# A change to a kernel

A Trainium2 kernel in raw Bass. Each change is traced through the code before it is run; then its result is given, and at the end why.

## The inputs

From the reference program:

~~~python
kernel_name = 'mk_adaln_ffn_d2_seqx_r4_7b47c7'
~~~

The reference program's inputs, by name, type and shape:

~~~text
x: float32 [16, 256, 256]
fside_16xSxS_0: float32 [16, 256, 256]
cond_64: float32 [16, 64]
mask_BxS_bk0: bool [16, 256]
L0_cond_g_in: float32 [256]
L0_cond_null_attn_bias: float32 [16]
L0_cond_Wq: float32 [256, 1024]
L0_cond_Wkv: float32 [256, 128]
L0_cond_Wo: float32 [1024, 256]
L0_cond_g_out: float32 [256]
L0_ffn_router_w: float32 [8, 256]
L0_ffn_W1: float32 [8, 256, 1024]
L0_ffn_b1: float32 [8, 1024]
L0_ffn_W2: float32 [8, 1024, 256]
L0_ffn_b2: float32 [8, 256]
L1_cond_wt: float32 [8, 256]
L1_cond_wg: float32 [8, 64]
L1_cond_w_gate: float32 [8, 256, 128]
L1_cond_w_up: float32 [8, 256, 128]
L1_cond_w_down: float32 [8, 128, 256]
L1_cond_sw_gate: float32 [256, 256]
L1_cond_sw_up: float32 [256, 256]
L1_cond_sw_down: float32 [256, 256]
L1_ffn_gate_w: float32 [8, 256]
L1_ffn_gate_b: float32 [8]
L1_ffn_expert_w: float32 [8, 256, 256]
L1_ffn_expert_b: float32 [8, 256]
~~~

## The kernel

This version passes the check below. Parts that the changes do not touch are left out, as marked.

~~~python
import numpy as np
def kernel_body(
    nc, x, side, cond_t, null_kv, mask, g_in, null_bias, wq, wkv, wo, router_t,
    w1, b1, w2, b2, wt_t, wg_t, moe_gate, moe_up, moe_down, sw_gate, sw_up, sw_down,
    gate_w_t, gate_b, expert_w_t, expert_b, g_out, out,
):
    from contextlib import ExitStack
    import concourse.bass as bass
    from concourse import mybir
    F32 = mybir.dt.float32
    BF16 = mybir.dt.bfloat16
    F16 = mybir.dt.float16
# ... lines 13 to 18 left out
    B, S, D = 16, 256, 256
    KD = D // P
    NB = S // P
# ... lines 22 to 30 left out
    QL = S // 4
# ... lines 32 to 46 left out
    RT = 3
# ... lines 48 to 51 left out
    with ctx:
        def sb(name, shape, dt=F32):
            return ctx.enter_context(nc.sbuf_tensor(name, shape, dt))
        def sem(name):
            return ctx.enter_context(nc.semaphore(name))
        psum = ctx.enter_context(nc.psum_tensor("psum", [P, 8, 512], F32))
# ... lines 58 to 61 left out
        class Arena:
            def __init__(self, base):
                self.base, self.at = base, 0
            def take(self, *shape, rows=P):
                n = int(np.prod(shape))
                ap = self.base[0:rows, self.at:self.at + n]
# ... lines 68 to 76 left out
        before = sb("before", [P, P])
# ... lines 78 to 127 left out
        mask_u8 = A.take(B * S // 4, rows=1).bitcast(U8)
# ... lines 129 to 193 left out
        pos_i = sb("pos_i", [P, NC], I32)
# ... lines 195 to 290 left out
        wg_s = V.take(E1, rows=64)
        cond_s = V.take(B, rows=64)
# ... lines 293 to 307 left out
        NU = NC // 2
        N = Arena(arena)
        p_s = N.take(NC, D)
        yg = [N.take(D) for _ in range(NU)]
# ... lines 312 to 324 left out
        yk = [N.take(2 * NB, D) for _ in range(RT)]
# ... lines 326 to 372 left out
        pos_k_i = sb("pos_k_i", [P, NC, 2], I32)
# ... lines 374 to 382 left out
        y2_dram = nc.dram_tensor("y2_sorted", [TILES2 * P, D], F32, kind="Internal").ap()
# ... lines 384 to 423 left out
        last_ps = sem("last_ps")
        at_done = sem("at_done")
        o_ps = sem("o_ps")
        o_ev = sem("o_ev")
        dch = sem("dch")
        ovar = sem("ovar")
        osd = sem("osd")
        hnorm = sem("hnorm")
        h_ps = sem("h_ps")
        h_ev = sem("h_ev")
        h_st = [sem(f"h_st{k}") for k in range(4)]
        lg_ps = sem("lg_ps")
        lsub = sem("lsub")
        lexp = sem("lexp")
        cpart = sem("cpart")
        csum = sem("csum")
        tie_in = sem("tie_in")
        tie_ps = sem("tie_ps")
        onehot = sem("onehot")
        tab_ps = sem("tab_ps")
        tab_ps2 = sem("tab_ps2")
        onehot2 = sem("onehot2")
        table = sem("table")
        got = [sem(f"got{k}") for k in range(2)]
        g_ps = sem("g_ps")
        g_ev = sem("g_ev")
        up_ps = sem("up_ps")
        up_ev = sem("up_ev")
        t_ps = sem("t_ps")
        t_eva = sem("t_eva")
        t_evd = sem("t_evd")
        dn_ps = sem("dn_ps")
        dn_ev = sem("dn_ev")
        y_st = [sem(f"y_st{k}") for k in range(2)]
        cgc = sem("cgc")
        cg_ps = sem("cg_ps")
        a_add = sem("a_add")
        a_x1 = sem("a_x1")
        a_t = sem("a_t")
        a_tc = sem("a_tc")
        a_gu = sem("a_gu")
        a_lk = sem("a_lk")
        a_lkd = sem("a_lkd")
        a_md = sem("a_md")
        a_lg = sem("a_lg")
        a_d = sem("a_d")
        a_dc = sem("a_dc")
        tie_in2 = sem("tie_in2")
        tie_ps2 = sem("tie_ps2")
        c_g = sem("c_g")
        c_gc = sem("c_gc")
        c_up = sem("c_up")
        c_lk = sem("c_lk")
        c_lkd = sem("c_lkd")
        c_md = sem("c_md")
        c_mt = sem("c_mt")
        c_mtc = sem("c_mtc")
        c_dn = sem("c_dn")
        c_yc = sem("c_yc")
        d_z1 = sem("d_z1")
        d_z = sem("d_z")
        d_zt = sem("d_zt")
        d_ztc = sem("d_ztc")
        d_keep = sem("d_keep")
        d_lg = sem("d_lg")
        d_ch = sem("d_ch")
        d_sub = sem("d_sub")
        d_exp = sem("d_exp")
        d_ok = sem("d_ok")
        d_e = sem("d_e")
        d_ge = sem("d_ge")
        d_r1 = sem("d_r1")
        d_res = sem("d_res")
        d_all = sem("d_all")
        f_r = sem("f_r")
        ld_x2 = [sem(f"ld_x2{k}") for k in range(4)]
        a_got = [sem(f"a_got{k}") for k in range(4)]
# ... lines 501 to 507 stand in the diff
        ld_vg = sem("ld_vg")
        null_got = sem("null_got")
        nch = sem("nch")
        l_sub, l_e, l_p, l_t, l_tc, l_pv = simmed, exped, normed, turned, pt_ev, pv
        l_ac, l_oc, l_ht, l_htc, l_lg, late_qk = at_ev, o_ev, h_ps, h_ev, lg_ps, scores
        lt_ps, lt_ev, l_in, l_out, l_rows, l_beat, l_won, l_rep = cpart, csum, tie_in, tie_ps, recip, at_done, last_ps, v_ps
        def hold(eng, s, value):
            eng.wait_ge(s, value)
            eng.sem_inc(held)
        NSETUP = 8
        NGSETUP = 6
        NCONST = 10
        NGCONST = 7
        NLD = 10
        def branch(eng):
            eng.wait_ge(early, 2)
            return eng.value_load(early_i[0:1, 0:1], min_val=0, max_val=1) == 1
        S_FREE, T_FREE, PV_FREE = 2, 2, 2
        def more_gates(eng):
            eng.wait_ge(d_all, 1)
            return eng.value_load(many_i[0:1, 0:1], min_val=0, max_val=1) == 1
        eb_in = sem("eb_in")
        eb_ok = sem("eb_ok")
        eb_set = sem("eb_set")
        NEB = 3
        NLD2 = 6
        NLDG = 5
        NLD3 = 3
        NCH = 10
        block = ctx.enter_context(nc.Block())
        SH_X, SH_T, SH_G = 4, 10, 12
        SH_L = 6
        def unit(v):
            c = 4 * v if v < NU // 2 else 4 * (v - NU // 2) + 1
            return slice(c, c + NB + 1, NB), (c, c + NB)
        NULL_UNITS = {11: (0, 1), 12: (2, 3), 13: (4, 5), 14: (6, 7)}
        UNIT_CHUNKS = [c for v in range(NU) for c in unit(v)[1]]
        def up_bank(b):
            return 4 if isinstance(b, int) and b >= SH_G else 1
        def late_shared(s):
            return range(SH_G, SH_G + 2) if s == 0 else range(SH_G + 1 + s, min(SH_G + 2 + s, B))
        def shared_products(eng, b, u):
            for q in range(NSH):
                hold(eng, a_lk, 3 * (2 * b + q + 1))
                eng.tensor_tensor(leak[q], gu[q][:, 0:S], leak[q], ALU.subtract).then_inc(a_lkd, 1)
                hold(eng, a_lkd, 2 * b + q + 1)
                eng.tensor_tensor(mid[u][q], leak[q], gu[q][:, S:], ALU.mult).then_inc(a_md, 1)
        @block.sync
        def _(sp):
            for s in h_st + y_st:
                sp.sem_inc(s, 16)
            xr = x.rearrange("(c p) d -> p c d", p=P)
            late_x = x.rearrange("(c t s) d -> t s c d", t=2, s=S)
            late_side = side.rearrange("(j t) q k -> t q j k", t=2)
            def load_x():
                for u in range(4):
                    cs = slice(u * NC // 4, (u + 1) * NC // 4)
                    sp.dma_start(x2[:, cs, :], xr[:, cs, :]).then_inc(ld_x2[u], 16)
            def load_shared():
                for dst, src in (
                    (wt_s, wt_t.rearrange("(k p) e -> p k e", p=P)),
                    (sg_s, sw_gate.rearrange("(k p) m -> p k m", p=P)), (su_s, sw_up.rearrange("(k p) m -> p k m", p=P)),
                    (md_s[:, E1:, :], sw_down.rearrange("(k p) d -> p k d", p=P)),
                    (wg_s, wg_t), (cond_s, cond_t),
                ):
                    sp.dma_start(dst, src).then_inc(ld_v, 16)
            sp.dma_start(mask_u8, mask).then_inc(ld_mask, 16)
            for t in range(2):
                sp.dma_start(x_l[t * QL:(t + 1) * QL, :, :], late_x[t, KEY0:S, :, :]).then_inc(ld_x[0], 16)
            for dst, src in (
                (gin[:, :], g_in), (wkv_r, wkv.rearrange("(k p) n -> p k n", p=P)),
                (wq_s, wq.rearrange("(k p) n -> p k n", p=P)), (nb_bc[:, :], null_bias.partition_broadcast(P)),
                (nk_col[0:DH, :], null_kv[0:1, :].rearrange("a d -> d a")),
                (nk_col[DH:P, :], null_kv[0:1, :].rearrange("a d -> d a")),
                (nv_col[0:DH, :], null_kv[1:2, :].rearrange("a d -> d a")),
                (nv_col[DH:P, :], null_kv[1:2, :].rearrange("a d -> d a")),
                (gout[:, :], g_out), (router[:, :, :], router_t.rearrange("(k p) e -> p k e", p=P)),
# ... lines 585 to 604 left out
            with sp.Else():
                for t in range(2):
                    rows = slice(t * QL, (t + 1) * QL)
                    sp.dma_start(bias_l[rows, :, 0:QL], late_side[t, KEY0:S, :, KEY0:S]).then_inc(ld_bias, 16)
# ... lines 609 to 631 left out
            def store_tiles(tiles, rows, late):
                def store_tile(i, u):
                    sp.wait_ge(dn_ev, i + 1 + 2)
                    sp.dma_start(rows[bass.ds(i * P, P), :], y_s[u]).then_inc(y_st[u], 16)
# ... lines 636 to 648 left out
            with sp.If(general):
                store_tiles(TILES, y_dram, False)
                for v in range(NU // 2):
# ... lines 652 to 655 left out
            for v in range(NU // 2, NU):
# ... lines 657 to 671 left out
            with sp.Fori(0, TILES2 // RT) as r:
                for u in range(RT):
                    sp.wait_ge(c_yc, RT * r + u + 1)
                    sp.dma_start(y2_dram[bass.ds((RT * r + u) * P, P), :], c_y[u]).then_inc(c_st[u], 16)
# ... lines 676 to 691 left out
        def _(pool):
# ... lines 693 to 712 left out
                hold(pool, turned, g + 1)
                if s == 0:
                    hold(pool, last_ps, b + 1)
                src, dst, ri = pr[:, s % NPR, :], pn[:, s % NPN, :], rinv[:, s % NPR, :]
                pool.tensor_tensor(p_last[:, :, s % 2, s // 2], src[:, P:SW:S + 1], ri, ALU.mult)
                pool.tensor_scalar(dst[:, 0:W0], src[:, 0:W0], ri[:, 0:1], None, ALU.mult)
                pool.tensor_scalar(dst[:, W0:SW], src[:, W0:SW], ri[:, 1:2], None, ALU.mult).then_inc(normed, 1)
            with pool.If(general):
                pool.sem_inc(normed, NPR)
                pool.memset(e_first[0:1, :], 0.0).then_inc(gconst, 1)
                pool.memset(xn_t[:, :, 0:1], 0.0).then_inc(gconst, 1)
                pool.memset(v_last, 0.0).then_inc(gconst, 1)
                pool.wait_ge(gconst, 3)
                pool.memset(e_first[0:1, 0:1], 1.0).then_inc(gconst, 1)
                pool.memset(slot[:, :], 1.0).then_inc(slots, 1)
                pool.iota(token_i[:, :], [[P, NC]], base=0, channel_multiplier=1).then_inc(slots, 1)
                pool.memset(reserved[:, :], 0.0).then_inc(slots, 2)
                pool.wait_ge(ld_bias, 48)
                for c0 in (1, W0 + 1 + P):
                    pool.affine_select(out=bias[:, :, c0:c0 + P], in_=bias[:, :, c0:c0 + P], compare_op=ALU.is_ge, fill=-BIG,
                                       base=0, pattern=[[0, H], [-1, P]], channel_multiplier=1).then_inc(gconst, 1)
                pool.wait_ge(gsetup, NGSETUP)
                pool.sem_inc(gconst, 1)
                with pool.Fori(0, B) as b:
                    for s in range(H):
                        norm_head(b, s)
            with pool.Else():
                pool.wait_ge(ld_bias, 64)
                pool.wait_ge(const, NCONST)
                for t in range(2):
                    if t:
                        pool.wait_ge(gconst, 1)
                    rows = bias_l[t * QL:(t + 1) * QL, :, 0:QL]
                    pool.affine_select(out=rows, in_=rows, compare_op=ALU.is_ge, fill=-BIG, base=0,
                                       pattern=[[0, NPAIR], [-1, QL]], channel_multiplier=1).then_inc(gconst, 1)
                pool.wait_ge(gconst, 2)
                pool.iota(token_i[:, 0:NTW], [[P, NTW]], base=1, channel_multiplier=1).then_inc(slots, 1)
                pool.wait_ge(slots, 1)
                for t in range(2):
                    pool.iota(seq_i[t * QL:(t + 1) * QL, :], [[2 * KEY0, NTW]], base=(t + 1) * KEY0, channel_multiplier=0).then_inc(slots, 1)
                pool.wait_ge(slots, 3)
                pool.iota(row_i[:, :], [[KEY0, B]], base=-CAPACITY, channel_multiplier=1).then_inc(slots, 1)
                pool.wait_ge(gsetup, 5)
                for t in range(2):
                    pool.tensor_copy(bias_p[t][:, :, QL], bias_l[:, :, QL]).then_inc(slots, 1)
                pool.wait_ge(slots, 6)
                def masked_bias(c, first):
                    for t in range(2):
                        if not first:
                            hold(pool, l_sub, 2 * c - 1 + t)
                        pool.tensor_tensor(bias_p[t][:, :, 0:QL], bias_l[:, :, 0:QL],
                                           pen_l[:, bass.ds(2 * c + t, 1), :].broadcast_to([P, NPAIR, QL]), ALU.add).then_inc(l_bp, 1)
                masked_bias(0, True)
                with pool.Fori(1, NTW) as c:
                    masked_bias(c, False)
            def gather_rows(dst, rows, idx, done):
                pool.indirect_dma_start(dst, None, rows, bass.IndirectOffsetOnAxis(ap=idx, axis=0)).then_inc(done, 16)
            def gathers(tiles, rows, late):
                for i in range(tiles):
                    pool.wait_ge(g_ps, i + 1)
                    gather_rows(gath[i % 2], rows, row_tok[:, i:i + 1], got[i % 2])
                    if late and i == min(NULL_UNITS):
                        for u in range(2):
                            pool.wait_ge(y_st[u], 16 * (E0 // 2) + 16)
                        for k in range(2):
                            gather_rows(y_null[:, k, :], y_late[0:E0 * P, :], null_i[:, k:k + 1], null_got)
                pool.wait_ge(y_st[0], 16 * ((tiles + 1) // 2) + 16)
                pool.wait_ge(y_st[1], 16 * (tiles // 2) + 16)
            pool.wait_ge(table, 1)
            with pool.If(general):
                for u in range(4):
                    pool.wait_ge(h_st[u], 16 * (NC // 4) + 16)
                gathers(TILES, h_dram, False)
            with pool.Else():
                pool.wait_ge(l_hs, 32)
                gathers(TILES_L, h_late, True)
            def expert_rows(rows, first):
                for i in range(first, NC):
# ... lines 791 to 797 stand in the diff
                expert_rows(y_late, NU)
            pool.wait_ge(a_md, NSH * SH_X)
            with pool.Fori(SH_X // 2, SH_T // 2) as r:
                for u in range(2):
                    shared_products(pool, 2 * r + u, u)
            pool.wait_ge(table, 2)
            for u in range(2):
                pool.wait_ge(a_st[u], 16 * (B // 2))
# ... lines 806 to 811 stand in the diff
            for b in range(SH_T, SH_G):
                shared_products(pool, b, b % 2)
            for i in range(RT, TILES2):
                choice_rows(i)
            for u in range(RT):
                pool.wait_ge(c_st[u], 16 * (TILES2 // RT))
# ... lines 818 to 826 stand in the diff
            b_s, b_t, b_pv, b_a, b_b = bank[0:2], bank[2:4], bank[4:6], bank[6], bank[7]
            def project_x(b, first):
                pe.wait_ge(xnorm, b + 1)
                if not first:
                    pe.wait_ge(o_ev, b)
                for k in range(KD):
                    for n in range(NB):
                        mm = pe.transpose(b_a[:, k * S + n * P:k * S + (n + 1) * P], xn[:, n, k * P:(k + 1) * P], ident[:, :])
                mm.then_inc(x_ps, 1)
                pe.wait_ge(x_ev, b + 1)
                if not first:
                    pe.wait_ge(v_ev, b)
                for k in range(KD):
                    mm = pe.matmul(b_b[:, 0:S], wk_s[:, k, :], xn_t[:, k, 1:1 + S], start=k == 0, stop=k == KD - 1)
                mm.then_inc(k_ps, 1)
                for j in range(4):
                    bk = (b_a, b_b)[j % 2]
                    if j == 1:
                        pe.wait_ge(k_ev, b + 1)
                    if j >= 2:
                        pe.wait_ge(q_ev, 4 * b + j - 1)
                    for i in range(2):
                        for k in range(KD):
                            c = (2 * j + i) * P
                            mm = pe.matmul(bk[:, i * S:(i + 1) * S], wq_s[:, k, c:c + P], xn_t[:, k, 1:1 + S],
                                           start=k == 0, stop=k == KD - 1)
                    mm.then_inc(q_ps, 1)
            def project_v(b):
                pe.wait_ge(q_ev, 4 * b + 4)
                for n in range(NB):
                    o = b_b[:, S + n * DH:S + (n + 1) * DH]
                    for k in range(KD):
                        pe.matmul(o, xn_t[:, k, n * P:(n + 1) * P], wv_s[:, k, :], start=k == 0, stop=n == 1 and k == KD - 1)
                    if n == 0:
                        pe.matmul(o, e_first[0:1, :], null_v[0:1, :], start=False, stop=True)
                for n in range(NB):
                    o = b_b[96:P, S + P + n * DH:S + P + (n + 1) * DH]
                    for k in range(KD):
                        mm = pe.matmul(o, xn_t[:, k, 97 + n * P:129 + n * P], wv_s[:, k, :], start=k == 0, stop=k == KD - 1)
                mm.then_inc(v_ps, 1)
            def qk(b, s):
                g, bk = b * H + s, b_s[s % 2]
                half = slice(DH * (s % 2), DH * (s % 2) + DH)
                if s == 0:
                    pe.wait_ge(q_ev, 4 * b + 4)
                    pe.wait_ge(k_ev, b + 1)
                hold(pe, simmed, g + 1)
                pe.matmul(bk[:, 0:SW], ones_bf[0:1, :], penalty[0:1, bass.ds(b, 1), :].rearrange("p a c -> p (a c)"),
                          start=True, stop=False)
                for c0, w, n in ((0, W0, 0), (W0, W1C, 1)):
                    mm = pe.matmul(bk[:, c0:c0 + w], q_t[half, s // 2, n * P:(n + 1) * P], k_t[half, 0:w],
                                   start=False, stop=n == NB - 1)
                mm.then_inc(scores, 1)
            def turn(b, s):
                g, bk = b * H + s, b_t[s % 2]
                pe.wait_ge(normed, g + 1 + NPR)
                pe.wait_ge(pt_ev, g + 1)
                for n, c0 in enumerate((0, W0, W0 + P)):
                    mm = pe.transpose(bk[:, n * P:(n + 1) * P], pn[:, s % NPN, c0:c0 + P], ident[:, :])
                mm.then_inc(turned, 1)
            def weigh(b, s):
                g, j = b * H + s, s // 2
                pe.wait_ge(pt_ev, g + 1 + T_FREE)
                if s == 0:
                    pe.wait_ge(v_ev, b + 1)
                if s % 4 == 0:
                    pe.wait_ge(at_ev, 4 * b + s // 4 + 1)
                o = b_pv[(s // 4) % 2][DH * (s % 2):DH * (s % 2) + DH, (j % 2) * S:(j % 2) * S + S]
                pe.matmul(o, v_s[:, 0, :], p_t[:, s % NPT, 0:S], start=True, stop=False)
                pe.matmul(o[:, P:S], v_s[:, 1, :], p_t[:, s % NPT, S:S + P], start=False, stop=True).then_inc(pv, 1)
            def last_keys(b):
                pe.wait_ge(normed, (b + 1) * H + NPR)
                pe.wait_ge(pt_ev, (b + 1) * H - 1 + T_FREE)
                for n in range(NB):
                    for hf in range(2):
                        mm = pe.matmul(b_t[0][DH * hf:DH * hf + DH, n * NPAIR:(n + 1) * NPAIR], v_last[96:P, n, :],
                                       p_last[96:P, n, hf, :], start=True, stop=True)
                mm.then_inc(last_ps, 1)
# ... lines 905 to 972 left out
            def attend_late(c, first, last):
# ... lines 974 to 976 left out
                if not first:
# ... lines 978 to 985 left out
                if not first:
# ... lines 987 to 995 left out
                if not last:
                    if not first:
# ... lines 998 to 1053 left out
            def rows_in(i, u, turn_no):
                hold(pe, got[u], 16 * turn_no + 16)
# ... lines 1056 to 1083 left out
            def experts(tiles):
                def tile(i, v, turn_no, e_down, e_up):
                    rows_in(i, (1 + v) % 2, turn_no)
# ... lines 1087 to 1195 left out
            def shared_up(b, q, first):
                if not first:
# ... lines 1198 to 1234 left out
            for v in range(NU):
                if v + 1 < NU:
# ... lines 1237 to 1259 left out
            def choice_in(i, u, turn_no):
                hold(pe, c_got[u], 16 * turn_no + 16)
# ... lines 1262 to 1285 left out
            def choice_step(i, u, turn_no, e_down, e_up):
                static = isinstance(i, int)
                down, up = not static or 4 <= i, not static or 1 <= i < TILES2 + 1
                if not static or i < TILES2:
                    choice_in(i, u, turn_no)
# ... lines 1291 to 1337 left out
            def gated_step(b, u):
                static = isinstance(b, int)
                front, back, v = not static or b < B, not static or b >= 2, (u - 2) % RT
                if back:
# ... lines 1342 to 1345 left out
                if back:
# ... lines 1347 to 1349 left out
                if back:
# ... lines 1351 to 1365 left out
            def every_expert(b, first):
                pe.wait_ge(d_keep, B + b + 1)
                for e in range(E2):
                    if not first or e >= 2:
# ... lines 1370 to 1381 left out
        def _(act):
# ... lines 1383 to 1406 left out
            def attend_late(c, first, last):
                if not first:
# ... lines 1409 to 1419 left out
                if not first:
# ... lines 1421 to 1538 left out
            for v in range(NU):
                if v + 1 < NU:
# ... lines 1541 to 1549 left out
            def choice_step(i, u, turn_no):
# ... lines 1551 to 1554 left out
                if not static or 4 <= i:
                    w = (u - 4) % RT
                    if not static or i - 4 >= RT:
                        hold(act, c_st[w], 16 * (turn_no - (2 if u == 0 else 1)))
# ... lines 1559 to 1587 left out
            def gated_step(b, u):
                static = isinstance(b, int)
                front, back = not static or b < B, not static or b >= 2
                if front:
                    copy_z(b, u)
                if back:
# ... lines 1594 to 1596 left out
                if back:
# ... lines 1598 to 1610 left out
            def every_expert(b, first):
                if not first:
                    act.wait_ge(d_e, 2 * B + E2 * b)
                act.copy(z_t[0], p_s[:, bass.ds(b * NB, NB), :]).then_inc(d_keep, 1)
                for e in range(E2):
                    act.wait_ge(d_e, 2 * B + E2 * b + e + 1)
                    if not first or e >= 2:
# ... lines 1618 to 1625 left out
        def _(dve):
# ... lines 1627 to 1668 left out
            def normalise_x(b, first):
                if not first:
# ... lines 1671 to 1728 left out
            def attend_late(c, first, last):
# ... lines 1730 to 1755 left out
                if not first:
# ... lines 1757 to 1815 left out
            def general_routing():
# ... lines 1817 to 1902 left out
                link(dve.tensor_copy(pos_i[:, :], pos))
                link(dve.tensor_scalar(hi_i[:, :], pos_i[:, :], 7, None, ALU.logical_shift_right))
# ... lines 1905 to 1932 left out
            def late_routing():
                b9, b8 = [P, NTW + 1, E0], [P, NTW, E0]
                rows = psum[:, 0:2, :].rearrange("p a f -> p (a f)")
# ... lines 1936 to 1970 left out
                for m in range(NTW):
                    key, own, later = key_l[:, m:m + 1], slice(m * P, (m + 1) * P), slice((m + 1) * P, NTW * P)
                    dve.tensor_scalar(beats[m][:, 0:(m + 1) * P], rows[:, 0:(m + 1) * P], key, None, ALU.is_lt)
                    if m < NTW - 1:
                        dve.tensor_scalar(beats[m][:, later], rows[:, later], key, None, ALU.is_le)
                    dve.scalar_tensor_tensor(tied[m], rows[:, own], key, before[:, :], ALU.is_equal, ALU.mult).then_inc(l_beat, 1)
# ... lines 1977 to 2032 left out
                odd = pos_i[:, :].rearrange("p (c t n) -> p c t n", t=2, n=NB)[:, :, :, NB - 1]
# ... lines 2034 to 2063 left out
            def add_bias(i, u, e, turn_no):
                dve.wait_ge(dn_ps, i + 1)
                dve.wait_ge(y_st[u], 16 * turn_no + 16)
# ... lines 2067 to 2075 left out
            def null_unit(v):
                add_null_e(2 * v)
                add_null_e(2 * v + 1)
                add_null_0(2 * v)
                add_null_0(2 * v + 1)
            def experts(tiles, late):
                scale_rows(0)
                dve.wait_ge(ld_b, 32)
                with dve.Fori(0, E0 // 2 if late else (tiles - 1) // 2) as r:
                    for v in range(2):
                        i = 1 + 2 * r + v
                        scale_rows(i)
                        add_bias(i - 1, v, relu_half(i - 1), r)
                if late:
                    for i in range(E0 + 1, tiles - 1):
                        scale_rows(i)
                        e = relu_half(i - 1)
                        if i == min(NULL_UNITS):
                            dve.wait_ge(null_got, 32)
                            for u in range(4):
                                dve.wait_ge(ld_x2[u], 16)
                        for v in NULL_UNITS.get(i, ()):
                            null_unit(v)
                        add_bias(i - 1, (i - 1) % 2, e, (i - 1) // 2)
                if tiles % 2 == 0:
                    scale_rows(tiles - 1)
                    add_bias(tiles - 2, 0, relu_half(tiles - 2), tiles // 2 - 1)
                add_bias(tiles - 1, (tiles - 1) % 2, relu_half(tiles - 1), (tiles - 1) // 2)
                dve.wait_ge(y_st[0], 16 * ((tiles + 1) // 2) + 16)
            general = branch(dve)
            with dve.If(general):
                dve.sem_inc(simmed, S_FREE)
                dve.sem_inc(pt_ev, T_FREE)
                dve.sem_inc(at_ev, PV_FREE)
                general_setup()
                normalise_x(0, True)
                copy_v(0)
                with dve.Fori(0, B - 1) as b:
                    attend(b, True)
                attend(B - 1, False)
                dve.wait_ge(o_ev, B + 1)
                for c in range(NC):
                    i = dve.bn_stats(xstat[:, c, :], tokens[:, c, :])
                i.then_inc(gch0, 1)
                dve.wait_ge(gch0, 3)
                for c in range(NC):
                    i = dve.bn_aggr(omv[:, c, :], xstat[:, c, :])
                i.then_inc(ovar, 1)
                dve.wait_ge(osd, 1)
                dve.reciprocal(r_rstd, r_rstd).then_inc(gch0, 1)
                dve.wait_ge(gch0, 4)
                dve.wait_ge(o_ev, B + 1)
                with dve.Fori(0, NC // 4) as r:
                    for u in range(4):
                        c = 4 * r + u
                        dve.wait_ge(h_ps, c + 1)
                        dve.wait_ge(h_st[u], 16 * r + 16)
                        dve.tensor_scalar(h_n[u], tokens[:, bass.ds(c, 1), :].rearrange("p a d -> p (a d)"),
                                          omv[:, bass.ds(c, 1), 0], r_rstd[:, bass.ds(c, 1)], ALU.subtract, ALU.mult).then_inc(hnorm, 1)
                dve.wait_ge(lg_ps, NC + 2)
                dve.tensor_copy(lg, bank[7][:, 0:NC * E0].rearrange("p (c e) -> p c e", e=E0)).then_inc(gch0, 1)
                dve.wait_ge(gch0, 5)
                general_routing()
                all_steps = steps[0]
                experts(TILES, False)
            with dve.Else():
                steps[0] = 0
                late_attention()
                late_routing()
                assert steps[0] <= all_steps
                dve.sem_inc(dch, all_steps - steps[0])
                steps[0] = all_steps
                experts(TILES_L, True)
            def place_weights():
                dve.wait_ge(ld_v, 16 * NLD2)
                bo = [64, B, E1]
                dve.tensor_tensor(cgo[0:64], cond_s.unsqueeze(2).broadcast_to(bo), wg_s.unsqueeze(1).broadcast_to(bo), ALU.mult).then_inc(cgc, 1)
                dve.wait_ge(cg_ps, 1)
# ... lines 2154 to 2161 stand in the diff
                    shared_products(dve, b, b % 2)
                    for i in range(NU + 4 * b, NU + 4 * b + 4):
                        add_rows(i, first)
            with dve.If(general):
                for u in range(4):
                    dve.wait_ge(ld_x2[u], 16)
                for i in range(NU):
                    add_rows(i, 0)
                place_weights()
                rows_and_products(0)
            with dve.Else():
                place_weights()
                rows_and_products(NU)
            dve.wait_ge(a_lg, B)
            dve.wait_ge(cgc, 2)
            b4 = [P, B, NB, E1]
            link(dve.tensor_tensor(glog.rearrange("p (b n) e -> p b n e", b=B),
                                   bank[7][:, 0:NC * E1].rearrange("p (b n e) -> p b n e", b=B, n=NB),
                                   cg.unsqueeze(2).broadcast_to(b4), ALU.add))
            link(dve.tensor_reduce(gnm, glog, AXX, ALU.max))
            dve.tensor_tensor(gex, glog, gnm.unsqueeze(2).broadcast_to(bc), ALU.subtract).then_inc(lsub, 1)
            dve.tensor_scalar(tok_h, token2_i[:, :], float(-T // 2), None, ALU.add)
            dve.memset(seg2, 1.0)
            dve.wait_ge(lexp, 2)
            link(dve.tensor_reduce(gsum, gex, AXX, ALU.add))
            link(dve.memset(seg2[:, :, 0:1], 0.0))
            link(dve.reciprocal(gsum, gsum))
            link(dve.tensor_tensor(glog, gex, gsum.unsqueeze(2).broadcast_to(bc), ALU.mult))
            rev_c = rev8[:, :].unsqueeze(1).broadcast_to(bc)
            rev_e = rev8[:, :].unsqueeze(2).broadcast_to(bt)
            for m, oh_k in ((m1, oh1), (m2, oh2)):
                link(dve.tensor_reduce(m, glog, AXX, ALU.max))
                link(dve.tensor_tensor(ghit, glog, m.unsqueeze(2).broadcast_to(bc), ALU.is_equal))
                link(dve.tensor_tensor(ghit, ghit, rev_c, ALU.mult))
                link(dve.tensor_reduce(gtop, ghit, AXX, ALU.max))
                link(dve.tensor_tensor(oh_k, gtop.unsqueeze(1).broadcast_to(bt), rev_e, ALU.is_equal))
                if m is m1:
                    link(dve.scalar_tensor_tensor(glog, oh1.rearrange("p e c -> p c e"), -4.0, glog, ALU.mult, ALU.add))
            link(dve.tensor_tensor(both, oh1, oh2, ALU.add))
            dve.sem_inc(tie_in2, 1)
            link(dve.scalar_tensor_tensor(gsum, m1, 1e-20, m2, ALU.add, ALU.add))
            link(dve.reciprocal(gsum, gsum))
            for k, m in enumerate((m1, m2)):
                link(dve.tensor_tensor(w_k[:, k, :], m, gsum, ALU.mult))
            dve.wait_ge(tie_ps2, 1)
            w = E1 * NC
            link(dve.tensor_tensor_scan(flat(run2), flat(seg2), bank[5][:, 0:w], 0.0, ALU.mult, ALU.add))
            link(dve.tensor_tensor(flat(rank2), flat(run2), bank[5][:, 0:w], ALU.subtract))
            link(dve.tensor_tensor(flat(rank2), flat(rank2), bank[4][:, 0:w], ALU.add))
            link(dve.tensor_scalar(cnt_i[:, :], run2[:, :, NC - 1], float(P - 1), None, ALU.add))
            link(dve.tensor_scalar(cnt_i[:, :], cnt_i[:, :], 7, None, ALU.logical_shift_right))
            link(dve.tensor_copy(ntile2, cnt_i[:, :]))
            link(dve.tensor_tensor_scan(tcum2, ones[:, 0:E1], ntile2, 0.0, ALU.mult, ALU.add))
            link(dve.tensor_tensor(tstart2, tcum2, ntile2, ALU.subtract))
            link(dve.scalar_tensor_tensor(rank2, tstart2.unsqueeze(2).broadcast_to(bt), float(P), rank2, ALU.mult, ALU.add))
            for k, oh_k in enumerate((oh1, oh2)):
                link(dve.tensor_tensor(prod2, rank2, oh_k, ALU.mult))
                link(dve.tensor_reduce(pos_k[:, :, k], prod2.rearrange("p e c -> p c e"), AXX, ALU.add))
            link(dve.tensor_copy(pos_k_i[:, :, :], pos_k))
            link(dve.tensor_scalar(hi_k_i[:, :, :], pos_k_i[:, :, :], 7, None, ALU.logical_shift_right))
            link(dve.tensor_copy(hi_k, hi_k_i.rearrange("p c k -> p k c")))
            link(dve.scalar_tensor_tensor(lo_k, hi_k, -float(P), pos_k.rearrange("p c k -> p k c"), ALU.mult, ALU.add))
            bx = [P, TILES2, E1 - 1]
            link(dve.tensor_tensor(tcmp2, iota_f[:, 0:TILES2].unsqueeze(2).broadcast_to(bx),
                                   tstart2[:, 1:E1].unsqueeze(1).broadcast_to(bx), ALU.is_ge))
            link(dve.tensor_reduce(tile_f2, tcmp2, AXX, ALU.add))
            link(dve.tensor_copy(tile_e2[:, :], tile_f2))
            NT2 = 2 * NC // NTC
            dve.wait_ge(rep_ok, 1)
            for m in range(NT2):
                if m >= NOH:
                    dve.wait_ge(tab_ps2, m - NOH + 1)
                k, c0, lo2, hi2 = m % 2, (m // 2) * NTC, oh_lo2[m % NOH], oh_hi2[m % NOH]
                cs = slice(c0, c0 + NTC)
                bl, bh = [P, P, NTC], [P, TILES2, NTC]
                dve.tensor_tensor(lo2, iota_rep, lo_k[:, k, cs].unsqueeze(1).broadcast_to(bl), ALU.is_equal)
                if m:
                    dve.wait_ge(onehot2, m)
                link(dve.tensor_tensor(oh_eq2, iota_rep[:, 0:TILES2, :], hi_k[:, k, cs].unsqueeze(1).broadcast_to(bh), ALU.is_equal))
                dve.tensor_tensor(hi2, oh_eq2, tok_h[:, cs].unsqueeze(1).broadcast_to(bh), ALU.mult).then_inc(onehot2, 1)
            dve.wait_ge(tab_ps2, NT2)
            dve.tensor_scalar(row_tok2[:, :], bank[3][:, 0:TILES2], float(T // 2), None, ALU.add).then_inc(table, 1)
            def split_bias():
                dve.memset(eb_rows, 0.0).then_inc(eb_ok, 1)
                dve.wait_ge(eb_in, 16)
                dve.tensor_copy(eb_part[0], eb_f).then_inc(eb_ok, 1)
                dve.wait_ge(eb_ok, 2)
                dve.tensor_tensor(eb_left, eb_f, eb_part[0], ALU.subtract).then_inc(eb_ok, 1)
                dve.wait_ge(eb_ok, 3)
                dve.tensor_copy(eb_part[1], eb_left).then_inc(eb_ok, 1)
                dve.wait_ge(eb_ok, 4)
                dve.tensor_tensor(eb_f, eb_left, eb_part[1], ALU.subtract).then_inc(eb_ok, 1)
                dve.wait_ge(eb_ok, 5)
                dve.tensor_copy(eb_part[2], eb_f).then_inc(eb_ok, 2)
            split_bias()
            def choice_step(i, u):
                static = isinstance(i, int)
                if not static or 3 <= i < TILES2 + 3:
                    dve.wait_ge(c_mt, i - 2)
                    dve.tensor_copy(c_midt[u], bank[1][:, 0:M1]).then_inc(c_mtc, 1)
                if not static or 1 <= i < TILES2 + 1:
                    v = (u - 1) % RT
                    hold(dve, c_lk, i)
                    dve.scalar_tensor_tensor(c_mid[v], c_leak[v], 0.01, c_leak[v], ALU.mult, ALU.max).then_inc(c_lkd, 1)
                    hold(dve, c_lkd, i)
                    dve.tensor_tensor(c_mid[v], c_mid[v], bank[2 + v][:, M1:2 * M1], ALU.mult).then_inc(c_md, 1)
            for i in range(2 * RT):
                choice_step(i, i % RT)
            with dve.Fori(2, TILES2 // RT) as r:
                for u in range(RT):
                    choice_step(RT * r + u, u)
            for i in range(TILES2, TILES2 + 3):
                choice_step(i, i % RT)
# ... lines 2275 to 2284 stand in the diff
                        base = z_s[u][:, n, :] if k else p_s[:, bass.ds(b * NB + n, 1), :].rearrange("p a d -> p (a d)")
                        m = dve.scalar_tensor_tensor(z_s[u][:, n, :], yk[u][:, 2 * n + k, :], w_k[:, k, bass.ds(b * NB + n, 1)], base,
                                                     ALU.mult, ALU.add)
                        if n == NB - 1:
                            m.then_inc(d_z if k else d_z1, 1)
                        yield
            def gates(b, u):
                at = [0]
                def glink(ins):
                    at[0] += 1
                    ins.then_inc(d_ch, 1)
                def gwait():
                    hold(dve, d_ch, 1 + NCH * b + at[0])
                hold(dve, d_lg, b + 1)
                glink(dve.scalar_tensor_tensor(flog, bank[1][:, 0:E2], 1.0 / S, gb_bc, ALU.mult, ALU.add))
                yield
                gwait()
                glink(dve.max(ftop, flog))
                yield
                gwait()
                dve.tensor_scalar(fnm, ftop[:, 0:1], -1.0, None, ALU.mult).then_inc(d_sub, 1)
                dve.tensor_scalar(fkeep, flog, ftop[:, 1:2], None, ALU.is_ge)
                dve.tensor_tensor(feq, ftop[:, 0:1], ftop[:, 1:2], ALU.is_equal)
                glink(dve.max_index(d_top[:, :], ftop, flog))
                yield
                gwait()
                dve.tensor_copy(d_ids[u][:, :], d_top[:, :])
                glink(dve.tensor_reduce(fcnt, fkeep, AXX, ALU.add))
                yield
                gwait()
                glink(dve.tensor_tensor(fcnt, fcnt, feq, ALU.add))
                hold(dve, d_exp, b + 1)
                glink(dve.tensor_tensor(fex, fex, fkeep, ALU.mult))
                yield
                gwait()
                glink(dve.tensor_tensor(fmany, fmany, fcnt, ALU.max))
                glink(dve.tensor_reduce(fsum, fex, AXX, ALU.add))
                yield
                gwait()
                glink(dve.reciprocal(fsum, fsum))
                yield
                gwait()
                glink(dve.tensor_scalar(fgate, fex, fsum[:, 0:1], None, ALU.mult))
                yield
                gwait()
                dve.tensor_copy(gate[:, bass.ds(b, 1), :].rearrange("p a e -> p (a e)"), fgate)
                dve.max(gsort[u], fgate).then_inc(d_ok, 1)
                assert at[0] == NCH, at[0]
            def weigh(b, u, turn_no):
                row = x2[:, bass.ds(b * NB, NB), :]
                for c in range(2):
                    hold(dve, d_ge, 2 * b + c + 1)
                    if c == 0 and (not isinstance(b, int) or b >= RT):
                        hold(dve, d_st[u], 16 * turn_no)
                    if c:
                        hold(dve, d_r1, b + 1)
                    dve.scalar_tensor_tensor(res[u], ge[c], gsort[u][:, c:c + 1], res[u] if c else row, ALU.mult, ALU.add
                                             ).then_inc(d_res if c else d_r1, 1)
                    yield
            def gated_step(b, u, turn_no):
                static, v = isinstance(b, int), (u - 2) % RT
                sums = sum_choices(b + 1, (u + 1) % RT, turn_no + (u + 1) // RT) if not static or b + 1 < B else iter(())
                chain = gates(b, u) if not static or b < B else iter(())
                outs = weigh(b - 2, v, turn_no - (u < 2)) if not static or b >= 2 else iter(())
                for first, then, times in ((chain, sums, 4), (chain, outs, 1), (chain, chain, 9), (outs, outs, 2), (sums, sums, 4)):
                    for _ in range(times):
                        next(first, None)
                        next(then, None)
            dve.wait_ge(a_md, NSH * SH_G)
            dve.memset(fmany, 0.0).then_inc(d_ch, 1)
            dve.wait_ge(d_ch, 1)
            dve.wait_ge(ld_v, 16 * (NLD2 + NLD3))
            for b in range(RT):
                for s in late_shared(b):
                    shared_products(dve, s, s % 2)
                if b == 0:
                    for _ in sum_choices(0, 0, 0):
                        pass
                gated_step(b, b, 0)
            dve.wait_ge(a_dc, NU)
# ... lines 2365 to 2371 left out
            def every_expert(b, first):
                for e in range(E2):
                    hold(dve, d_ge, 2 * B + E2 * b + e + 1)
                    if e == 0 and not first:
# ... lines 2376 to 2430 left out
~~~

## The check

Each version is built for the chip and then run in the instruction-level simulator with its race detector on. The run must end, and the outputs must be finite and agree with the reference within bounds. A version can fail by a data race, a semaphore race, a deadlock, NaN or inf, wrong values, a read of memory that it has not written, or a refusal by the build. The simulator fills memory that was never written with NaN and refuses most reads of bytes that still belong to an earlier tile.

## Change 1, to the kernel above

~~~diff
--- before.py
+++ after.py
@@ -501,7 +501,7 @@
         a_st = [sem(f"a_st{k}") for k in range(2)]
         c_got = [sem(f"c_got{k}") for k in range(3)]
         c_st = [sem(f"c_st{k}") for k in range(3)]
-        d_got = [sem(f"d_got{k}") for k in range(3)]
+        d_got = [sem(f"d_got{k}") for k in range(4)]
         d_st = [sem(f"d_st{k}") for k in range(3)]
         held = sem("held")
         rep_ok = sem("rep_ok")
@@ -791,7 +791,9 @@
                     c = UNIT_CHUNKS[i]
                     if i >= first + NU:
                         pool.wait_ge(a_x1, i - NU + 1)
-                    gather_rows(yg[i % NU], rows, pos_i[:, c:c + 1], a_got[i % NU // 4])
+                    if i >= first + 2:
+                        pool.wait_ge(a_got[(i - 2) % 4], 16 * ((i - 2 - first) // 4 + 1))
+                    gather_rows(yg[i % NU], rows, pos_i[:, c:c + 1], a_got[i % 4])
             with pool.If(general):
                 expert_rows(y_dram, 0)
             with pool.Else():
@@ -806,6 +808,8 @@
             def choice_rows(i):
                 if i >= RT:
                     pool.wait_ge(c_g, i - RT + 1)
+                if 2 <= i < 2 * RT:
+                    pool.wait_ge(c_got[(i - 2) % RT], 16 * ((i - 2) // RT + 1))
                 gather_rows(c_gath[i % RT], x1_dram, row_tok2[:, i:i + 1], c_got[i % RT])
             for i in range(RT):
                 choice_rows(i)
@@ -818,9 +822,12 @@
             for b in range(B):
                 if b >= RT:
                     pool.wait_ge(d_z, b - RT + 1)
-                for n in range(NB):
-                    for k in range(2):
-                        gather_rows(yk[b % RT][:, 2 * n + k, :], y2_dram, pos_k_i[:, b * NB + n, k:k + 1], d_got[b % RT])
+                for k in range(2):
+                    for n in range(NB):
+                        back = 4 * b + 2 * k + n - 2
+                        if back >= 0:
+                            pool.wait_ge(d_got[back % 4], 16 * (back // 4 + 1))
+                        gather_rows(yk[b % RT][:, 2 * n + k, :], y2_dram, pos_k_i[:, b * NB + n, k:k + 1], d_got[2 * k + n])
         @block.tensor
         def _(pe):
             pe.sem_inc(g_ps, 2)
@@ -2154,8 +2161,7 @@
                 dve.tensor_copy(cg.rearrange("p b e -> p (b e)"), bank[6][:, 0:B * E1]).then_inc(cgc, 1)
             def add_rows(i, first):
                 c = UNIT_CHUNKS[i]
-                if i % 4 == 0:
-                    dve.wait_ge(a_got[i % NU // 4], 64 * ((i - first) // NU + 1))
+                dve.wait_ge(a_got[i % 4], 16 * ((i - first) // 4 + 1))
                 dve.tensor_tensor(x2[:, c, :], x2[:, c, :], yg[i % NU], ALU.add).then_inc(a_x1, 1)
             def rows_and_products(first):
                 for b in range(SH_X):
@@ -2275,10 +2281,11 @@
             def sum_choices(b, u, turn_no):
                 if not isinstance(b, int) or b >= RT:
                     hold(dve, d_zt, b - RT + 1)
-                hold(dve, d_got[u], 64 * turn_no + 64)
                 if isinstance(b, int):
                     hold(dve, a_dc, NU // 2 + 1 + b // 2)
                 for k in range(2):
+                    for n in range(NB):
+                        hold(dve, d_got[2 * k + n], 16 * b + 16)
                     if k:
                         hold(dve, d_z1, b + 1)
                     for n in range(NB):
~~~

### Trace

1. Hunks in order.
   - Semaphores: `d_got` grows from 3 to 4.
   - `expert_rows` (Pool): a new wait on gather i-2, and gather i now increments `a_got[i % 4]` instead of `a_got[i % NU // 4]`. It writes `yg`.
   - `choice_rows` (Pool): a new wait on `c_got` for i = 2..5. It writes `c_gath`.
   - Final gathers (Pool): k becomes the outer loop, a wait on gather j-2 is added, and the semaphore becomes `d_got[2 * k + n]`. They write `yk`.
   - `add_rows` (DVE): one wait per row on `a_got[i % 4]`, where one wait per four rows stood.
   - `sum_choices` (DVE): the `d_got[u]` wait goes. Two waits per k come, on `d_got[2 * k + n]` at `16 * b + 16`.

2. Constants. P is 128, as the memory has 128 partitions and `KD = D // P` fits it. So NB = 2, NC = 16*256/128 = 32, NU = 16 and RT = 3. `first` is 0 in the general branch and NU in the other; both are multiples of 4.

3. Pool, `expert_rows(y_dram, 0)`. Gathers 0 and 1 carry no wait. For i=2 the wait is `a_got[0]` >= 16*(0//4+1) = 16, which gather 0 supplies. For i=3 it is `a_got[1]` >= 16. For i=4 it is `a_got[2]` >= 16, and gather 4 increments `a_got[0]`, whose earlier gather 0 was already seen complete. For i=16 the waits are `a_x1` >= 1 and `a_got[2]` >= 16*(14//4+1) = 64; gathers 2, 6, 10 and 14 make exactly 64. For i=31 it is `a_got[1]` >= 16*(29//4+1) = 128; residue 1 has gathers 1, 5, ..., 29, eight of them, 128. Every target is reachable by gathers already issued.

4. Pool, `expert_rows(y_late, NU)`. i=16 and 17 have no wait. i=18 waits `a_got[0]` >= 16*((18-2-16)//4+1) = 16, from gather 16. i=31 waits `a_got[1]` >= 16*((29-16)//4+1) = 64; gathers 17, 21, 25, 29 make 64. The `a_x1` condition i >= 32 never holds, so no slot of `yg` is written twice in this branch.

5. Could two gathers in flight share one semaphore, so that a threshold is met by partial counts? The Trainium skill's DMA page warns that a shared semaphore can reach its value before the earlier transfer has landed, because 16 engines post their increments independently. Here gather i+4 is issued after Pool waited at i+2 for the full count of gather i. Only gathers i and i-1 can be outstanding together, and their residues modulo 4 differ. Each multiple of 16 therefore belongs to one gather, and that suspicion falls.

6. DVE, `add_rows`. General, i=0: `a_got[0]` >= 16. i=15: `a_got[3]` >= 64, gathers 3, 7, 11, 15. i=16: `a_got[0]` >= 16*(16//4+1) = 80, the fifth gather of residue 0, which is gather 16. i=31: `a_got[3]` >= 128. Late branch: `rows_and_products(NU)` starts at i = NU+4*0 = 16 with 16*((16-16)//4+1) = 16, and ends at i=31 with 64. Writer and reader agree on both slot `yg[i % NU]` and count. The removed wait covered rows i..i+3, and each of those rows now has its own wait, so no read lost its guard.

7. Is a slot overwritten too early? Gather 16 rewrites `yg[0]` after `a_x1` >= 1, which the DVE add of row 0 posts by `.then_inc(a_x1, 1)`. The line `pool.wait_ge(a_x1, i - NU + 1)` is retained.

8. `choice_rows`. i=2 waits `c_got[0]` >= 16; i=3, after `c_g` >= 1, waits `c_got[1]` >= 16; i=4 waits `c_got[2]` >= 16; i=5 waits `c_got[0]` >= 16*(3//3+1) = 32, from gather 3, which was issued two calls earlier. From i=6 the condition is false and the `c_g` wait alone is left, as before. Can i=2 stall Pool for something Pool itself owes? Gather 0 was issued just before and depends on nothing later, so the stall ends. PE's `hold(pe, c_got[u], 16 * turn_no + 16)` still matches one gather per turn.

9. Final gathers, with j = 4b+2k+n. b=0: j=0 and 1 have no wait; j=2 waits `d_got[0]` >= 16; j=3 waits `d_got[1]` >= 16. b=1, j=4: back=2, `d_got[2]` >= 16. b=3, j=12: first `d_z` >= 1, then back=10, `d_got[2]` >= 48; gathers 2, 6, 10 give 48. b=15, j=63: back=61, `d_got[1]` >= 16*(15+1) = 256; residue 1 has j = 1, 5, ..., 61, sixteen gathers, 256. The semaphore index 2k+n equals j%4, so increments and waits name the same gather. The modulo-4 argument of step 5 holds again.

10. The destination is still `yk[b % RT][:, 2 * n + k, :]` and the index `pos_k_i[:, b * NB + n, k:k + 1]`. Swapping the loops changes order only; four disjoint slices are written.

11. DVE, `sum_choices`. For b=0 and k=0 the holds are `d_got[0]`, `d_got[1]` >= 16, then slices 2n+0 are read, which those gathers wrote. For k=1 the holds are `d_got[2]`, `d_got[3]` >= 16 and `d_z1`, then slices 2n+1 are read. The n loop of holds finishes before either read of that k. For b=15 the targets are 256, all reachable. The first argument is the true batch: `gated_step` passes `b + 1`, the same value used for `d_zt` and for the `p_s` index. A threshold such as `1 + NCH * b + at[0]` already scales a dynamic b, so `16 * b + 16` needs no new kind of expression.

12. Could the holds on k=1 sit after a yield and close a cycle? Pool's gathers for batch b need `d_z` >= b-2, so sums up to b-3 finished. In `gated_step(b)` the DVE sums b+1, which needs `d_z` >= b-1, while sums 0..b finished in earlier steps because the last pair drains `sums`. The yields remain four, so the draining count is unchanged. No cycle appears.

13. Is `yk` reused safely? Gather b waits `d_z` >= b-2, posted by the last k=1 operation of batch b-3. The Trainium skill says VectorE's queue is strict FIFO, and each of those operations writes after it has read, under the unchanged `d_z` line. The removed joint wait also ordered k=1 data before k=0 arithmetic, but k=0 reads none of it.

14. Extra `held` increments: three more per batch. No printed line waits on `held`. Moving `a_dc` before the `d_got` holds changes only the order of two conditions both met independently of this DVE point.

15. Semaphore space. The printed declarations come to about 110, and lines 384 to 423 are left out, so the exact total cannot be formed; one more is small growth. Users of `d_got` or `a_got` in left-out lines are not visible; none is printed.

16. Weighing. The counts match in both branches, at first, middle and last trips; every gather on `a_got`, `c_got` or `d_got` has its own full-count wait and no two outstanding ones of these share a semaphore. The riskiest new access is the k=1 read of `yk`, whose guard moved after the k=0 work; `hold(dve, d_got[2 * k + n], 16 * b + 16)` closes it, matched by Pool's `d_got[2 * k + n]`. The forecast is a pass.

Verdict before the run: it passes the check (chance of passing: 91 in 100).

### Result

The version passed the check. It also gave the right result on a Trainium2 chip.

## Why change 1 passed

A near version failed with a semaphore race:

~~~text
SemaphoreRace: Pool (I-1131) waits for semaphore $226 a_got0 >= 16, which can be met by Pool (I-1125) (incremented it to 16) and also by Pool (I-1128) (incremented it to 32): on hardware the wait may pass after either.
~~~

From that version to this one:

~~~diff
--- before.py
+++ after.py
@@ -502,5 +502,5 @@
         c_got = [sem(f"c_got{k}") for k in range(3)]
         c_st = [sem(f"c_st{k}") for k in range(3)]
-        d_got = [sem(f"d_got{k}") for k in range(3)]
+        d_got = [sem(f"d_got{k}") for k in range(4)]
         d_st = [sem(f"d_st{k}") for k in range(3)]
         held = sem("held")
@@ -792,7 +792,7 @@
                     if i >= first + NU:
                         pool.wait_ge(a_x1, i - NU + 1)
-                    if first and i >= first + 2:
-                        pool.wait_ge(a_got[(i - 2) % NU // 4], 16 * ((i - 2) % 4 + 1))
-                    gather_rows(yg[i % NU], rows, pos_i[:, c:c + 1], a_got[i % NU // 4])
+                    if i >= first + 2:
+                        pool.wait_ge(a_got[(i - 2) % 4], 16 * ((i - 2 - first) // 4 + 1))
+                    gather_rows(yg[i % NU], rows, pos_i[:, c:c + 1], a_got[i % 4])
             with pool.If(general):
                 expert_rows(y_dram, 0)
@@ -823,10 +823,10 @@
                 if b >= RT:
                     pool.wait_ge(d_z, b - RT + 1)
-                for n in range(NB):
-                    for k in range(2):
-                        back = 4 * b + 2 * n + k - 2
+                for k in range(2):
+                    for n in range(NB):
+                        back = 4 * b + 2 * k + n - 2
                         if back >= 0:
-                            pool.wait_ge(d_got[back // 4 % RT], 64 * (back // 4 // RT) + 16 * (back % 4 + 1))
-                        gather_rows(yk[b % RT][:, 2 * n + k, :], y2_dram, pos_k_i[:, b * NB + n, k:k + 1], d_got[b % RT])
+                            pool.wait_ge(d_got[back % 4], 16 * (back // 4 + 1))
+                        gather_rows(yk[b % RT][:, 2 * n + k, :], y2_dram, pos_k_i[:, b * NB + n, k:k + 1], d_got[2 * k + n])
         @block.tensor
         def _(pe):
@@ -2162,6 +2162,5 @@
             def add_rows(i, first):
                 c = UNIT_CHUNKS[i]
-                if i % 4 == 0:
-                    dve.wait_ge(a_got[i % NU // 4], 64 * ((i - first) // NU + 1))
+                dve.wait_ge(a_got[i % 4], 16 * ((i - first) // 4 + 1))
                 dve.tensor_tensor(x2[:, c, :], x2[:, c, :], yg[i % NU], ALU.add).then_inc(a_x1, 1)
             def rows_and_products(first):
@@ -2283,8 +2282,9 @@
                 if not isinstance(b, int) or b >= RT:
                     hold(dve, d_zt, b - RT + 1)
-                hold(dve, d_got[u], 64 * turn_no + 64)
                 if isinstance(b, int):
                     hold(dve, a_dc, NU // 2 + 1 + b // 2)
                 for k in range(2):
+                    for n in range(NB):
+                        hold(dve, d_got[2 * k + n], 16 * b + 16)
                     if k:
                         hold(dve, d_z1, b + 1)
~~~

The rule is the DMA page's, and the message agrees: when two DMAs in flight share a semaphore, a wait for the earlier one's count can be met by increments of the later.

The likeliest break was the throttle wait on gather i-2 while gather i-1 is still in flight. The near version had `pool.wait_ge(a_got[(i - 2) % NU // 4], 16 * ((i - 2) % 4 + 1))`. In the late branch, i=18 waits `a_got[0]` >= 16, yet gathers 16 and 17 both increment `a_got[0]`. This matches the message: I-1125 takes it to 16 and I-1128 to 32. That I-1125 and I-1128 are gathers 16 and 17 is likely, since the message prints only ids.

Here `a_got[i % 4]` gives gathers i-2 and i-1 different semaphores. Gather i+4 shares gather i's, but Pool has already waited at i+2 for gather i's full count. `add_rows` waits on the same residue with `16 * ((i - first) // 4 + 1)`.

The last gathers had the same shape: waiting for 16 of 64 on one `d_got`. `d_got[2 * k + n]` with four semaphores removes it, and `hold(dve, d_got[2 * k + n], 16 * b + 16)` guards each read. The near version's `d_got` waits were not named by the message.

The trace in hindsight. Step 5 decided it: it asked whether partial counts could meet a threshold and closed this by the distance-two wait against the modulo-four semaphore; step 9 carried that over to `d_got`. Recounting gives the same targets: i=31 waits 128 in the general branch and 64 in the late one, and j=63 waits 256.

Step 15's total rests on left-out declarations. Step 14's remark that `a_dc` is met independently rests on left-out lines. The result settles both for this build, and the deadlock doubt of step 12. The run on the chip agreed too.

To carry over. When a wait on one DMA's completion is added and a later DMA can be in flight together with that one, check that the two do not increment the same semaphore, and that the semaphore's next user is issued only after the earlier full count was awaited.
